# A change to a kernel

A Trainium2 kernel in raw Bass. Each change is traced through the code before it is run; then its result is given, and at the end why.

## The inputs

From the reference program:

~~~python
kernel_name = 'mk_xattn_ffn_d4_seqx_r8_0f51ea'
~~~

The reference program's inputs, by name, type and shape:

~~~text
x: float32 [32, 64, 128]
ctx_1024: float32 [32, 64, 128]
mask_BxS2_bf1: bool [32, 64]
mask_BxSxS2_bk0: bool [32, 64, 64]
L0_xattn_Wq: float32 [128, 128]
L0_xattn_bq: float32 [128]
L0_xattn_Wk: float32 [128, 128]
L0_xattn_bk: float32 [128]
L0_xattn_Wv: float32 [128, 128]
L0_xattn_bv: float32 [128]
L0_xattn_Wo: float32 [128, 128]
L0_xattn_bo: float32 [128]
L0_ffn_w1: float32 [128, 512]
L0_ffn_b1: float32 [512]
L0_ffn_w2: float32 [512, 128]
L0_ffn_b2: float32 [128]
L1_xattn_ln_gamma: float32 [128]
L1_xattn_ln_beta: float32 [128]
L1_xattn_w_q: float32 [128, 1024]
L1_xattn_w_kv: float32 [128, 2048]
L1_xattn_w_out: float32 [1024, 128]
L1_xattn_b_out: float32 [128]
L1_xattn_gate: float32 [1]
L1_ffn_router_w: float32 [128, 14]
L1_ffn_router_b: float32 [14]
L1_ffn_shared_w1: float32 [2, 128, 128]
L1_ffn_shared_b1: float32 [2, 128]
L1_ffn_shared_w2: float32 [2, 128, 128]
L1_ffn_shared_b2: float32 [2, 128]
L1_ffn_routed_w1: float32 [14, 128, 128]
L1_ffn_routed_b1: float32 [14, 128]
L1_ffn_routed_w2: float32 [14, 128, 128]
L1_ffn_routed_b2: float32 [14, 128]
L2_xattn_Wg: float32 [128, 8]
L2_xattn_bg: float32 [8]
L2_xattn_W1: float32 [8, 128, 512]
L2_xattn_b1: float32 [8, 512]
L2_xattn_W2: float32 [8, 512, 128]
L2_xattn_b2: float32 [8, 128]
L2_ffn_w_router: float32 [8, 128]
L2_ffn_w_gate: float32 [8, 352, 128]
L2_ffn_w_up: float32 [8, 352, 128]
L2_ffn_w_down: float32 [8, 128, 352]
L3_xattn_Wq: float32 [128, 128]
L3_xattn_Wk: float32 [128, 128]
L3_xattn_Wv: float32 [128, 128]
L3_xattn_Wo: float32 [128, 128]
L3_ffn_w_gate: float32 [384, 128]
L3_ffn_w_up: float32 [384, 128]
L3_ffn_w_down: float32 [128, 384]
~~~

## The kernel

This version passes the check below. Parts that the changes do not touch are left out, as marked.

~~~python
from contextlib import ExitStack
import concourse.bass as bass
from concourse import mybir
ALU = mybir.AluOpType
ACT = mybir.ActivationFunctionType
F32 = mybir.dt.float32
F32R = mybir.dt.float32r
U8 = mybir.dt.uint8
U32, I32 = mybir.dt.uint32, mybir.dt.int32
AX = mybir.AxisListType.X
P = 128
B, S, D = 32, 64, 128
TOK = B * S
NT = TOK // P
GT = 4
NG = NT // GT
GW = GT * P
H = 16
HP = H // 2
TILE = P
NTILE = 2 * TOK // TILE + 7
NB = NTILE + 1
CH = 8
NCH = 2 * NT // CH
EPS = 1e-5
NEG = -1.0e30
ROUND = 1.5 * 2.0 ** 23
def live(t):
    return not isinstance(t, int) or 0 <= t < NT
def past(t, k):
    return not isinstance(t, int) or t >= k
def before_end(t, k):
    return not isinstance(t, int) or t < NT - k
def pipeline(eng, step, lo, hi, end, first=0):
    for n in range(first, lo):
        step(n, n % 2)
    with eng.Fori(lo, hi - 1, 2) as i:
        step(i, lo % 2)
        step(i + 1, (lo + 1) % 2)
    for n in range(hi, end):
        step(n, n % 2)
class Layer:
    def __init__(self):
        self.tensor = self.vector = self.scalar = self.gpsimd = self.sync = None
        self.done = None
def tile_of(x, t):
    return x[:, bass.ds(t, 1), :].rearrange("p a d -> p (a d)")
def columns(x, t, n):
# ... lines 49 to 54 stand in the diff
    def __call__(self, n):
        return self.sem, self.base + n
CONTINUED = {"routed_hidden_in_psum": "hidden_in_psum", "routed_hidden": "h_ready", "routed_y_in_psum": "y_in_psum",
             "routed_weights_high": "w_high_ready", "routed_weights_split": "w_split", "routed_combined": "combined",
             "routed_rows_turned": "xnT_in_psum", "routed_rows_split": "xnT_ready", "routed_y": "on_ready",
             "x_max": "x1_ready", "rows_max": "mx_ready", "rows_turned": "sm_ready", "one_max": "rc_ready",
             "max_spread": "tmp_ready", "scale_set": "gates_chain", "inv_set": "logits_ready",
             "by_gated_set": "logits_in_psum", "o_inverse": "x_plus_norm", "gate_up_in_psum": "routed_rows_high",
             "gate_up_here": "routed_silu", "gate_up_max": "routed_w_turned"}
class Shared:
    def __init__(self, nc, ctx):
        self.nc, self.ctx, self.counted = nc, ctx, {}
    def sb(self, name, shape, dt=F32):
        return self.ctx.enter_context(self.nc.sbuf_tensor(name, shape, dt))
    def ps(self, name, shape, dt=F32):
        return self.ctx.enter_context(self.nc.psum_tensor(name, shape, dt))
    def sem(self, name):
        return self.ctx.enter_context(self.nc.semaphore(name))
    def counted_semaphore(self, name, total):
        if not total:
            return Signal(None, 0)
        name = CONTINUED.get(name, name)
        sem, base = self.counted.get(name) or (self.sem(name), 0)
        self.counted[name] = (sem, base + total)
        return Signal(sem, base)
class Norm:
    def __init__(self, sh, sb, tag, m, kind="norm"):
        self.st, self.mv = sb(f"{tag}_stats", [P, 2, 6]), sb(f"{tag}_meanvar", [P, 2, 2])
        self.ve, self.rs = sb(f"{tag}_vareps", [P, 2, 1]), sb(f"{tag}_rstd", [P, 2, 1])
        self.stats_chain = sh.counted_semaphore(f"{kind}_stats_chain", 2 * NT)
        self.var_ready = sh.counted_semaphore(f"{kind}_var_ready", NT)
        self.rstd_ready = sh.counted_semaphore(f"{kind}_rstd_ready", NT)
        self.nhalf, self.passed = m.nhalf, m.passed
    def stats(self, dve, x, t, p):
        if past(t, 2):
            dve.wait_ge(*self.rstd_ready(t - 1))
        dve.bn_stats(self.st[:, p, :], x).then_inc(self.stats_chain.sem, 1)
        dve.wait_ge(*self.stats_chain(2 * t + 1))
        apart(dve, self)
        dve.bn_aggr(self.mv[:, p, :], self.st[:, p, :]).then_inc(self.stats_chain.sem, 1)
        dve.wait_ge(*self.stats_chain(2 * t + 2))
        dve.tensor_scalar(self.ve[:, p, :], self.mv[:, p, 1:2], EPS, None, ALU.add).then_inc(self.var_ready.sem, 1)
    def rstd(self, pool, t, p, applied):
        pool.wait_ge(*self.var_ready(t + 1))
        if past(t, 2):
            pool.wait_ge(*applied(t - 1))
        pool.tensor_tensor(self.rs[:, p, :], self.ve[:, p, :], self.nhalf[:, :], ALU.pow).then_inc(self.rstd_ready.sem, 1)
    def apply(self, dve, out, x, t, p):
        dve.wait_ge(*self.rstd_ready(t + 1))
        return dve.tensor_scalar(out, x, self.mv[:, p, 0:1], self.rs[:, p, 0:1], ALU.subtract, ALU.mult)
class NormAll:
    def __init__(self, sh, m, split):
        self.seen = sh.counted_semaphore("all_stats", NT)
        self.aggregated = sh.counted_semaphore("all_aggregated", NT)
        self.var_ready = sh.counted_semaphore("all_var_ready", NG)
        self.rstd_ready = sh.counted_semaphore("all_rstd_ready", NG)
        self.xn_ready = sh.counted_semaphore("all_xn_ready", NG)
        self.xnT_ps = sh.counted_semaphore("all_xnT_in_psum", NG)
        self.xnT_ready = sh.counted_semaphore("all_xnT_ready", NG)
        self.split_ready = sh.counted_semaphore("all_xnT_split", NG if split else 0)
        self.m, self.split = m, split
        self.bank = m.banks[0]
        self.route = None
    def tile_stats(self, dve, t):
        out = self.m.stats[:, bass.ds(t, 1), :].rearrange("p o s -> p (o s)")
        dve.bn_stats(out, tile_of(self.m.X, t)).then_inc(self.seen.sem, 1)
    def stats(self, dve, g, seen=False):
        m = self.m
        ts = slice(g * GT, (g + 1) * GT)
        if not seen:
            for t in range(g * GT, (g + 1) * GT):
                self.tile_stats(dve, t)
        self.aggregate(dve, g)
    def aggregate(self, dve, g):
        m = self.m
        ts = slice(g * GT, (g + 1) * GT)
        dve.wait_ge(*self.seen(g * GT + GT))
        for t in range(g * GT, (g + 1) * GT):
            dve.bn_aggr(m.meanvar[:, t, :], m.stats[:, t, :]).then_inc(self.aggregated.sem, 1)
        dve.wait_ge(*self.aggregated(g * GT + GT))
# ... lines 135 to 149 left out
    def turn(self, pe, g):
# ... lines 151 to 153 left out
        for i in range(GT):
            tr = pe.transpose(self.bank[:, i * P:(i + 1) * P], self.m.xn[:, g * GT + i, :], self.m.ident[:, :])
        tr.then_inc(self.xnT_ps.sem, 1)
    def evacuate(self, act, g):
        act.wait_ge(*self.xnT_ps(g + 1))
        cols = slice(g * GW, (g + 1) * GW)
# ... lines 160 to 162 left out
    def low_part(self, pool, g):
        pool.wait_ge(*self.xnT_ready(g + 1))
        cols = slice(g * GW, (g + 1) * GW)
        hi, lo = self.split
        pool.tensor_tensor(lo[:, cols], self.m.XNT[:, cols], hi[:, cols], ALU.subtract).then_inc(self.split_ready.sem, 1)
def small_head_attention(sh, m, tag, start, w, bias):
# ... lines 169 to 172 left out
    with ExitStack() as scope:
        def sb(name, shape, dt=F32):
            return scope.enter_context(nc.sbuf_tensor(f"{tag}_{name}", shape, dt))
# ... lines 176 to 189 left out
    J0, J1 = m.banks[0], m.banks[1]
# ... lines 191 to 197 left out
    k_ps, k_ready, kexp_ready = signal("k_in_psum", NT), signal("k_ready", NT), signal("kexp_ready", NT)
# ... lines 199 to 207 left out
    def tensor(pe):
        m.begin(pe, start)
        pe.wait_ge(*m.weights0)
        def turn_x(t, p):
# ... lines 212 to 214 left out
            else:
                pe.wait_ge(*k_ready(1))
            pe.transpose(J0[:, 0:P], xn[:, p, :], m.ident[:, :]).then_inc(xnT_ps.sem, 1)
# ... lines 218 to 229 left out
        def keys(t, p):
            if past(t, 1):
                pe.wait_ge(*xnT_ready(t))
            pe.matmul(J0[:, 0:P], w["k"], columns(m.ctxT, t, P), start=True, stop=True).then_inc(k_ps.sem, 1)
        wv = w["v"].rearrange("p (c u d) -> p c u d", u=2, d=dh)
        def values(t, p):
# ... lines 236 to 238 left out
            for b in range(2):
                for u in range(2):
                    mm = pe.matmul(J1[u * S:(u + 1) * S, b * S:(b + 1) * S], ctx1[:, p, b * S:(b + 1) * S],
                                   wv[:, :, u, :], start=True, stop=True)
            mm.then_inc(v_ps.sem, 1)
        def turn_probs(t, p):
# ... lines 245 to 247 left out
            for c in range(HP):
                tr = pe.transpose(pP[:, c // 4, c % 4 * P:c % 4 * P + P],
                                  prob[:, p, 2 * c:2 * c + 2, :].rearrange("p h k -> p (h k)"), m.ident[:, :])
                if c % 4 == 3:
                    tr.then_inc(probT_ps.sem, 1)
        def turn_out(t, p):
# ... lines 254 to 256 left out
            pe.transpose(J2[:, 0:P], on[:, p, :], m.ident[:, :]).then_inc(oT_ps.sem, 1)
        def queries(t, p, last=False):
            pe.wait_ge(*xnT_ready(t + 1))
            if not last:
                pe.wait_ge(*k_ready(t + 2))
# ... lines 262 to 297 left out
    def scalar(act):
# ... lines 299 to 305 left out
        def values(t, p):
# ... lines 307 to 311 left out
            for u in range(2):
                rows = slice(u * S, (u + 1) * S)
                act.activation(vbd[rows, p, :, u::2, 0:dh], J1[rows, 0:P].rearrange("p (b c d) -> p b c d", b=2, d=dh),
                               ACT.Copy).then_inc(v_ready.sem, 1)
        def step(n, p):
# ... lines 317 to 322 left out
            if live(n):
# ... lines 324 to 326 left out
                evac(kT[:, p, :], J0[:, 0:P], k_ps, t + 1, k_ready, bias["k"])
# ... lines 328 to 351 left out
    def gpsimd(pool):
# ... lines 353 to 359 left out
        def step(n, p):
            if live(n + 1):
                norm.rstd(pool, n + 1, 1 - p, xn_ready)
            if live(n):
                t = n
                pool.wait_ge(*k_ready(t + 1))
# ... lines 366 to 375 left out
                pool.tensor_copy(ctx1[:, p, :], columns(m.ctxT, t, P)).then_inc(ctx1_ready.sem, 1)
# ... lines 377 to 430 left out
class AheadOfAttention:
    def __init__(self, sh, m, w, store):
# ... lines 433 to 435 left out
        self.k_ps, self.k_ready = sh.counted_semaphore("k_in_psum", NG), sh.counted_semaphore("k_ready", NG)
        self.v_ps, self.v_ready = sh.counted_semaphore("v_in_psum", NG), sh.counted_semaphore("v_ready", NG)
    def keys(self, pe):
        m = self.m
        pe.wait_ge(*m.turns.ready(3 * m.turns.E))
        for g in range(NG):
            pe.matmul(m.banks[2 + g], self.w["k"], m.ctxT[:, g * GW:(g + 1) * GW], start=True, stop=True
                      ).then_inc(self.k_ps.sem, 1)
    def keep_keys(self, act):
        for g in range(NG):
            act.wait_ge(*self.k_ps(g + 1))
            act.activation(self.kT[:, g * GW:(g + 1) * GW], self.m.banks[2 + g], ACT.Copy).then_inc(self.k_ready.sem, 1)
    def values(self, pe):
        m = self.m
        wv = self.w["v"].rearrange("p (c u d) -> p c u d", u=2, d=D // H)
        for g in range(NG):
# ... lines 452 to 455 left out
            for i in range(GT):
                for b in range(2):
                    at = (g * GT + i) * P + b * S
                    for u in range(2):
                        mm = pe.matmul(m.banks[6 + g % 2][u * S:(u + 1) * S, i * P + b * S:i * P + (b + 1) * S],
                                       m.ctxT[:, at:at + S], wv[:, :, u, :], start=True, stop=True)
# ... lines 462 to 467 left out
def prepared_attention(sh, m, tag, masks, w, ahead):
# ... lines 469 to 472 left out
    with ExitStack() as scope:
        def sb(name, shape, dt=F32):
            return scope.enter_context(nc.sbuf_tensor(f"{tag}_{name}", shape, dt))
# ... lines 476 to 486 left out
    L.norm = norm
    pS, pP, pO, J2 = (m.pair0, m.wide[0]), m.wide[1], m.banks[6], m.banks[7]
    free = m.all_written["E3"]
    signal = sh.counted_semaphore
    vones = signal("vones_set", 5)
    q_ps, q_all = signal("q_in_psum", NG), signal("q_ready", NG)
    qT_ready, kexp_ready, vbd_ready = signal("ctx1_ready", NT), signal("kexp_ready", NT), signal("vbd_filled", 2 * NT)
    scores_ready, mx_ready, sub_ready = signal("scores_ready", NT), signal("max_chain", NT), signal("sub_ready", NT)
    prob_ready, probT_ps, probT_ready = signal("prob_ready", NT), signal("probT_in_psum", 2 * NT), signal("probT_ready", 2 * NT)
    o_ps, rc_chain, on_ready = signal("o_in_psum", NT), signal("rc_chain", 2 * NT), signal("on_ready", NT)
    oT_ps, oT_ready, out_ps = signal("oT_in_psum", NT), signal("oT_ready", NT), signal("out_in_psum", NT)
    x_done = signal("x_done", NT)
    L.done = x_done(NT)
    LO, HI, END = 7, NT - 1, NT + 5
    def tensor(pe):
        pe.wait_ge(*free)
        pe.wait_ge(*masks)
        def queries(g):
            norm.turn(pe, g)
            pe.wait_ge(*norm.xnT_ready(g + 1))
            if g >= 2:
                pe.wait_ge(*q_all(g - 1))
            pe.matmul(m.banks[6 + g % 2], w["q"], m.XNT[:, g * GW:(g + 1) * GW], start=True, stop=True
                      ).then_inc(q_ps.sem, 1)
        def scores(t, p):
            pe.wait_ge(*qT_ready(t + 1))
            pe.wait_ge(*kexp_ready(t + 1))
            if past(t, 2):
                pe.wait_ge(*sub_ready(t - 1))
            apart(pe, m)
            for u in range(2):
                pe.matmul(pS[p][:, u, :].rearrange("p (h k) -> p h k", k=S), m.hidden_square[:, :],
                          m.hidden_keys[:, bass.ds(t, 1), :].broadcast_to([P, HP, S]), start=True, stop=False,
                          skip_group_check=True)
            for b in range(2):
                for u in range(2):
                    rows = slice(u * S, (u + 1) * S)
                    mm = pe.matmul(pS[p][b * S:(b + 1) * S, u, :], qT[rows, p, b * S:(b + 1) * S],
                                   kexp[rows, p, b].rearrange("p h k -> p (h k)"), start=False, stop=True,
                                   skip_group_check=True)
            mm.then_inc(scores_ready.sem, 1)
        def turn_out(t, p):
            pe.wait_ge(*on_ready(t + 1))
            if past(t, 1):
                pe.wait_ge(*oT_ready(t))
            pe.transpose(J2[:, 0:P], on[:, p, :], m.ident[:, :]).then_inc(oT_ps.sem, 1)
        def weigh_values(t, p):
            pe.wait_ge(*probT_ready(2 * t + 2))
            pe.wait_ge(*vbd_ready(2 * t + 2))
            if past(t, 1):
                pe.wait_ge(*on_ready(t))
            for c in range(HP):
                for b in range(2):
                    mm = pe.matmul(pO[b * S:(b + 1) * S, c * 18:c * 18 + 18], probT[:, p, c, b * S:(b + 1) * S],
                                   vbd[:, p, b, 2 * c:2 * c + 2, :].rearrange("p h d -> p (h d)"),
                                   start=True, stop=True)
            mm.then_inc(o_ps.sem, 1)
        def project(t, p):
            pe.wait_ge(*oT_ready(t + 1))
            if past(t, 1):
                pe.wait_ge(*x_done(t))
            pe.matmul(J2[:, P:2 * P], oT[:, p, :], w["o"], start=True, stop=True).then_inc(out_ps.sem, 1)
        def turn_probs(t, p):
            pe.wait_ge(*prob_ready(t + 1))
            if past(t, 1):
                pe.wait_ge(*probT_ready(2 * t))
            for c in range(HP):
                tr = pe.transpose(pP[:, c // 4, c % 4 * P:c % 4 * P + P],
                                  prob[:, p, 2 * c:2 * c + 2, :].rearrange("p h k -> p (h k)"), m.ident[:, :])
                if c % 4 == 3:
                    tr.then_inc(probT_ps.sem, 1)
        def step(n, p):
            q = 1 - p
            if live(n):
                scores(n, p)
            if live(n - 3):
                turn_out(n - 3, q)
            if live(n - 2):
                weigh_values(n - 2, p)
            if live(n - 3):
# ... lines 567 to 573 stand in the diff
        scores(1, 1)
        queries(3)
        pe.wait_ge(*q_all(NG))
        turn_probs(0, 0)
        pipeline(pe, step, LO, HI, END, 2)
    def scalar(act):
        def queries(g):
            norm.evacuate(act, g)
            act.wait_ge(*q_ps(g + 1))
            act.activation(m.XNT[:, g * GW:(g + 1) * GW], m.banks[6 + g % 2], ACT.Copy).then_inc(q_all.sem, 1)
        def values(t, p):
            if past(t, 2):
                act.wait_ge(*o_ps(t - 1))
            for u in range(2):
                rows = slice(u * S, (u + 1) * S)
                act.activation(vbd[rows, p, :, u::2, 0:dh],
                               ahead.v[rows, bass.ds(t, 1), :, :].rearrange("p o b (c d) -> p (o b) c d", d=dh),
                               ACT.Copy).then_inc(vbd_ready.sem, 1)
        def exps(t, p):
            act.wait_ge(*sub_ready(t + 1))
            pr = prob[:, p].rearrange("p h k -> p (h k)")
            act.activation(pr, pr, ACT.Exp, scale=scale).then_inc(prob_ready.sem, 1)
        def step(n, p):
            q = 1 - p
            if live(n - 3):
                t = n - 3
                act.wait_ge(*oT_ps(t + 1))
                if past(t, 2):
                    act.wait_ge(*out_ps(t - 1))
                act.activation(oT[:, q, :], J2[:, 0:P], ACT.Copy).then_inc(oT_ready.sem, 1)
            if live(n - 1):
                values(n - 1, q)
            if live(n - 1):
                t = n - 1
                if past(t, 2):
                    act.wait_ge(*o_ps(t - 1))
                for half in range(2):
                    act.wait_ge(*probT_ps(2 * t + half + 1))
                    act.activation(probT[:, q, 4 * half:4 * half + 4, :].rearrange("p c q -> p (c q)"), pP[:, half, :],
                                   ACT.Copy).then_inc(probT_ready.sem, 1)
            if live(n):
                exps(n, p)
        for g in range(3):
            queries(g)
        act.wait_ge(*vones(5))
        exps(0, 0)
        queries(3)
        pipeline(act, step, LO, HI, END, 1)
    def gpsimd(pool):
        pool.wait_ge(*free)
        pool.memset(vbd[:, :, :, :, :].rearrange("p a b h d -> p (a b h d)"), 0.0).then_inc(vones.sem, 1)
        for u in range(2):
            for a in range(2):
                pool.wait_ge(*vones(1 + 2 * u + a))
                pool.memset(vbd[u * S:(u + 1) * S, a, :, u::2, dh:dh + 1], 1.0).then_inc(vones.sem, 1)
        pool.wait_ge(*vones(5))
        pool.wait_ge(*ahead.k_ready(NG))
        def spread_keys(t, p):
            if past(t, 2):
                pool.wait_ge(*scores_ready(t - 1))
            for b in range(2):
                kk = ahead.kT[:, bass.ds(t * P + b * S, S)].rearrange("p (o k) -> p o k", o=1)
                ke = pool.tensor_tensor(kexp[:, p, b], kk.broadcast_to([P, HP, S]),
                                        m.hmask[:, :].rearrange("p (h o) -> p h o", o=1).broadcast_to([P, HP, S]),
                                        ALU.mult)
            ke.then_inc(kexp_ready.sem, 1)
        def queries(t, p):
            pool.wait_ge(*q_all(t // GT + 1 if isinstance(t, int) and t < LO else NG))
            pool.tensor_copy(qT[:, p, :], columns(m.XNT, t, P)).then_inc(qT_ready.sem, 1)
        def step(n, p):
            if live(n):
                spread_keys(n, p)
                queries(n, p)
        for t in range(2):
            spread_keys(t, t)
        for g in range(3):
            norm.rstd(pool, g)
        for t in range(2):
            queries(t, t)
        norm.rstd(pool, 3)
# ... lines 654 to 660 left out
        after = m.norm_after[tag]
# ... lines 662 to 701 left out
def wide_head_attention(sh, m, tag, start, w):
# ... lines 703 to 706 left out
    with ExitStack() as scope:
        def sb(name, shape, dt=F32):
            return scope.enter_context(nc.sbuf_tensor(f"{tag}_{name}", shape, dt))
# ... lines 710 to 726 left out
    J0, J1 = m.banks[0], m.banks[1]
# ... lines 728 to 737 left out
    k_ps, k_ready = signal("k_in_psum", 2 * NT), signal("k_ready", 2 * NT)
# ... lines 739 to 750 left out
    def tensor(pe):
        m.begin(pe, start)
        pe.wait_ge(*m.dispatch.owner_ready(1))
        def keys(t, p):
            for j in range(2):
                if past(t, 1):
                    pe.wait_ge(*q_ready(2 * t - 1 + j))
                for c in range(4):
                    cc = 4 * j + c
                    mm = pe.matmul((J1, J0)[j][:, c * P:(c + 1) * P], w["k"][:, cc * P:(cc + 1) * P],
                                   columns(m.ctxT, t, P), start=True, stop=True)
                mm.then_inc(k_ps.sem, 1)
        def values(t, p):
            pe.wait_ge(*ctx1_ready(t + 1))
            wv = w["v"].rearrange("p (c u d) -> p c u d", u=2, d=dh)
            for b in range(2):
                if before_end(t, 2):
                    pe.wait_ge(*k_ready(2 * t + b + 5))
# ... lines 769 to 772 left out
                for u in range(2):
                    mm = pe.matmul((J1, J0)[b][u * S:(u + 1) * S, :], ctx1[:, p, b * S:(b + 1) * S], wv[:, :, u, :],
                                   start=True, stop=True)
                mm.then_inc(v_ps.sem, 1)
        def turn_x(t, p):
# ... lines 778 to 780 left out
            else:
                pe.wait_ge(*k_ready(2 * t + 2))
            pe.transpose(J0[:, 0:P], xn[:, p, :], m.ident[:, :]).then_inc(xnT_ps.sem, 1)
        def queries(t, p):
            pe.wait_ge(*xnT_ready(t + 1))
            for j in range(2):
                if j == 0:
                    if past(t, 2):
                        pe.wait_ge(*v_ready(2 * t - 3))
                    else:
                        pe.wait_ge(*k_ready(2 * t + 1))
                for c in range(4):
                    cc = 4 * j + c
                    mm = pe.matmul((J1, J0)[j][:, c * P:(c + 1) * P], w["q"][:, cc * P:(cc + 1) * P], xnT[:, p, :],
                                   start=True, stop=True)
                mm.then_inc(q_ps.sem, 1)
        def scores(t, p):
            pe.wait_ge(*q_ready(2 * t + 2))
            pe.wait_ge(*k_ready(2 * t + 2))
# ... lines 800 to 809 left out
        def turn_probs(t, p):
# ... lines 811 to 815 left out
            for c in range(HP):
                tr = pe.transpose(pP[:, c // 4, c % 4 * P:c % 4 * P + P],
                                  prob[:, p, 2 * c:2 * c + 2, :].rearrange("p h k -> p (h k)"), m.ident[:, :])
# ... lines 819 to 833 left out
        def turn_out(t, p):
# ... lines 835 to 839 left out
            for c in range(HP):
                tr = pe.transpose(pP[:, c // 4, c % 4 * P:c % 4 * P + P], on[:, p, c * P:(c + 1) * P], m.ident[:, :])
# ... lines 842 to 874 left out
    def scalar(act):
        m.begin(act, start)
        def step(n, p):
# ... lines 878 to 893 left out
            if live(n - 1):
# ... lines 895 to 897 left out
                for j in range(2):
                    act.wait_ge(*q_ps(2 * t + j + 1))
                    act.activation(qT[:, q, 4 * j:4 * j + 4, :].rearrange("p c q -> p (c q)"), (J1, J0)[j],
# ... lines 901 to 909 left out
            if live(n):
# ... lines 911 to 913 left out
                for j in range(2):
                    act.wait_ge(*k_ps(2 * t + j + 1))
                    act.activation(kT[:, p, 4 * j:4 * j + 4].rearrange("p c b k -> p (c b k)"), (J1, J0)[j],
                                   ACT.Copy).then_inc(k_ready.sem, 1)
# ... lines 918 to 924 left out
    def gpsimd(pool):
        m.begin(pool, start)
        def context(t, p):
            if past(t, 2):
                pool.wait_ge(*v_ps(2 * t - 2))
            pool.tensor_copy(ctx1[:, p, :], columns(m.ctxT, t, P)).then_inc(ctx1_ready.sem, 1)
# ... lines 931 to 945 left out
    def vector(dve):
        m.begin(dve, start)
        def step(n, p):
# ... lines 949 to 992 left out
            if live(n - 2):
# ... lines 994 to 996 left out
                for b in range(2):
                    dve.wait_ge(*v_ps(2 * t + b + 1))
                    dve.tensor_copy(v[:, p, b].rearrange("p c d -> p (c d)"), (J1, J0)[b]).then_inc(v_ready.sem, 1)
# ... lines 1000 to 1011 left out
def experts(sh, m, tag, start, spec):
    nc = sh.nc
    E, C, gated, router, ER = spec["E"], spec["C"], spec.get("gated"), spec.get("router"), spec.get("ER", 0)
# ... lines 1015 to 1019 left out
    with ExitStack() as scope:
        def sb(name, shape, dt=F32):
            return scope.enter_context(nc.sbuf_tensor(f"{tag}_{name}", shape, dt))
# ... lines 1023 to 1026 left out
        h = sb("h", [P, 2, C, GW])
        if gated:
            sg = sb("sg", [P, 2, GW])
# ... lines 1030 to 1038 left out
    J0, J1 = m.banks[0], m.banks[1]
    norm = NormAll(sh, m, (XH, XL))
    xn, XNT, xn_ready, xnT_ready = m.xn, m.XNT, norm.xn_ready, norm.xnT_ready
    begun, after, beside = spec.get("begun", 0), spec.get("then_norm"), spec.get("beside")
    ring = m.banks[2:6]
    pair = [m.banks[2:4], m.banks[4:6], [J0, J1]]
    Y = [m.banks[6], m.banks[7]]
# ... lines 1046 to 1091 left out
    def y_bank(e, g):
        return (Y + [J0, J1])[g] if four and not has(e, 1) else Y[g % 2]
# ... lines 1094 to 1136 left out
    def route(pe, g):
        of = m.ctxT if router == "ctx" else XNT
        if router == "x":
            pe.wait_ge(*xnT_ready(g + 1))
        for t in range(g * GT, (g + 1) * GT):
            mm = pe.matmul(J1[:, t * ER:(t + 1) * ER], of[:, t * P:(t + 1) * P], spec["wr"], start=True, stop=True)
# ... lines 1143 to 1145 left out
    def tensor(pe):
# ... lines 1147 to 1151 left out
        if beside:
            for g in range(NG):
                beside.logit_products(pe, J1, m.ctxT, spec["beside_wr"], g)
# ... lines 1155 to 1163 left out
        def turn_weights(e, p):
            pe.wait_ge(*w_loaded[p](loads(e, p)))
            for k in range(3):
# ... lines 1167 to 1172 left out
                for c in range(C):
                    tr = pe.transpose((J0, J1, J0)[k][:, c * P:(c + 1) * P], raw[:, p, k, c * P:(c + 1) * P],
                                      m.ident[:, :])
# ... lines 1176 to 1178 left out
        def one(e, p):
# ... lines 1180 to 1189 left out
            def first(g):
                cols = slice(g * GW, (g + 1) * GW)
# ... lines 1192 to 1206 left out
            def second(e, p, g):
                u = NG * e + g
                if beside and g == 0:
                    beside.rank_products(pe, J1)
# ... lines 1211 to 1221 left out
            def between(g):
                if beside and g in (1, 2):
                    for j in range(2 * g - 2, 2 * g):
                        beside.table_products(pe, J1, j)
# ... lines 1226 to 1238 left out
        def middle():
# ... lines 1240 to 1244 left out
            for j in range(E * NT // P):
                tr = pe.transpose(J0[:, j * P:(j + 1) * P], gv[:, j * P:(j + 1) * P], m.ident[:, :])
            tr.then_inc(gT_ps.sem, 1)
            pe.wait_ge(*gT_ready(1))
            for g in range(NG):
# ... lines 1250 to 1252 left out
                pe.matmul(J1[:, :], gT[:, g * GT // R, :], b2sel[:, lo:lo + GT, :].rearrange("p t d -> p (t d)"),
                          start=True, stop=True).then_inc(b2_ps.sem, 1)
        over_experts(pe, one, middle)
    def scalar(act):
# ... lines 1257 to 1265 left out
        def turned(e, p):
            for k in range(3):
# ... lines 1268 to 1271 left out
                act.activation(dst, (J0, J1, J0)[k][:, 0:C * P], ACT.Copy).then_inc(w_turned.sem, 1)
# ... lines 1273 to 1304 left out
        if beside:
            beside.table(act, J1)
# ... lines 1307 to 1320 left out
    def gpsimd(pool):
# ... lines 1322 to 1348 left out
        if beside:
            for j in range(NCH):
                beside.owners(pool, j)
    def vector(dve):
# ... lines 1353 to 1373 left out
        if router:
            dve.wait_ge(*lg_ps(NG))
            lg = J1[:, 0:NT * ER].rearrange("p (t e) -> p t e", e=ER)
# ... lines 1377 to 1409 left out
        if beside:
            beside.choose(dve, J1, spec["beside_br"])
# ... lines 1412 to 1420 left out
        def one(e, p):
# ... lines 1422 to 1433 left out
            def second(e, p, g):
                u = NG * e + g
                if beside and g == 0:
                    beside.slots(dve, J1)
# ... lines 1438 to 1464 left out
        def middle():
            if router and spec.get("b2"):
                dve.wait_ge(*combined(NG * (E - 2) - 1))
                for g in range(NG):
                    dve.wait_ge(*b2_ps(g + 1))
                    xg = m.X[:, g * GT:(g + 1) * GT, :].rearrange("p t d -> p (t d)")
                    dve.tensor_tensor(xg, xg, J1[:, :], ALU.add).then_inc(b2_added.sem, 1)
# ... lines 1472 to 1475 left out
class Dispatch:
    def __init__(self, sh, m, tag, E, like=None):
        self.m, self.E = m, E
        signal = sh.counted_semaphore
        if like is None:
# ... lines 1481 to 1483 left out
            self.both, self.upto, self.ahead = (sb(f"route_{k}", [P, E, NT]) for k in ("both", "upto", "ahead"))
# ... lines 1485 to 1494 left out
        else:
            self.logits, self.first, self.second, self.work, self.at = (
                like.logits, like.first, like.second, like.work, like.at)
            self.both, self.upto, self.ahead = like.both, like.upto, like.ahead
# ... lines 1499 to 1506 left out
        self.blk_ready = signal("route_is_block_ready", NCH)
        self.ab_ready, self.ab_used = signal("route_ab_ready", NCH), signal("route_ab_used", NCH)
# ... lines 1509 to 1529 left out
    def choose(self, dve, bank, br):
# ... lines 1531 to 1547 left out
        dve.tensor_tensor(self.ahead[:, :, :], self.upto[:, :, :], self.both[:, :, :], ALU.subtract
# ... lines 1549 to 1560 left out
    def rank_products(self, pe, bank):
# ... lines 1562 to 1565 left out
        pe.matmul(bank[:, 0:NT * E], self.m.ones[:, :], one(self.ahead), start=False, stop=True, skip_group_check=True)
# ... lines 1567 to 1616 left out
    def table_products(self, pe, bank, j):
        p = j % 2
        pe.wait_ge(*self.ab_ready(j + 1))
        for k in range(CH):
            mm = pe.matmul(bank[:, 0:NB], self.Bm[:, p, k, :], self.A[:, p, k, :], start=j == 0 and k == 0,
                           stop=j == NCH - 1 and k == CH - 1, skip_group_check=True)
        mm.then_inc(self.ab_used.sem, 1)
    def table(self, act, bank):
        act.wait_ge(*self.ab_used(NCH))
# ... lines 1626 to 1647 left out
class TurnedWeights:
# ... lines 1649 to 1654 left out
    def begin(self, raw, src, bank, ident):
        self.raw, self.src, self.bank, self.ident = raw, src, bank, ident
# ... lines 1657 to 1659 left out
        p, raw = e % 2, self.raw
        if e == 0:
            sp.wait_ge(*self.zeroed(1))
        if e >= 2:
            sp.wait_ge(*self.in_psum(3 * e - 3))
        for k in range(2):
            src = self.src[k][e]
            sp.dma_start(raw[:, p, k, 0:2 * P].rearrange("p (c h) -> p c h", h=P),
                         src[0:2 * P, :].rearrange("(c p) h -> p c h", p=P)).then_inc(self.raw_here[p].sem, 16)
            sp.dma_start(raw[0:96, p, k, 2 * P:3 * P], src[2 * P:352, :]).then_inc(self.raw_here[p].sem, 16)
        sp.dma_start(raw[:, p, 2, 0:352], self.src[2][e]).then_inc(self.raw_here[p].sem, 16)
    def turn(self, pe, q):
        e, k = q // 3, q % 3
        pe.wait_ge(*self.raw_here[e % 2](80 * (e // 2 + 1)))
        if q >= 1:
            pe.wait_ge(*self.ready(q))
        for c in range(self.C):
            tr = pe.transpose(self.bank[:, c * P:(c + 1) * P], self.raw[:, e % 2, k, c * P:(c + 1) * P], self.ident)
        tr.then_inc(self.in_psum.sem, 1)
    def keep(self, act, q):
        e, k = q // 3, q % 3
        n = self.C * P
        dst = self.last[:, e, :, :].rearrange("p c d -> p (c d)") if k == 2 else self.first[:, e, k * n:(k + 1) * n]
        act.wait_ge(*self.in_psum(q + 1))
        act.activation(dst, self.bank[:, 0:n], ACT.Copy).then_inc(self.ready.sem, 1)
def dispatched_experts(sh, m, tag, start, spec):
    nc = sh.nc
    E, C, gated, disp = spec["E"], spec["C"], spec.get("gated"), spec["dispatch"]
    W1, W2, back, turns = spec["w1"], spec["w2"], spec["back"], spec.get("turns")
    L = Layer()
    with ExitStack() as scope:
        def sb(name, shape, dt=F32):
            return scope.enter_context(nc.sbuf_tensor(f"{tag}_{name}", shape, dt))
        xg, XT = sb("rows", [P, 4, D]), sb("XT", [P, 2, TILE])
        h, y = sb("h", [P, 2, C, TILE]), sb("y", [P, 3, D])
        WE = sb("weights", [P, 2, W1.shape[2]])
        if gated:
            sg = sb("sg", [P, 2, C, TILE])
        if turns:
            turns.begin(sb("raw", [P, 2, 3, 3 * P]), spec["turn_from"], m.banks[5], m.ident[:, :])
    norm = NormAll(sh, m, None) if gated else NormRows(sh, m)
    xn_ready = norm.xn_ready
    T, Y, J1 = m.banks[0:2], m.banks[6:8], m.banks[1]
    rows, yrows = m.rows_dram, m.y_dram
    signal = sh.counted_semaphore
    def uses(n, k):
        return (NTILE + n - 1 - k) // n
    rows_stored = signal("routed_rows_stored", 16 * NG)
    x_here = [signal(f"routed_rows_here{k}", 16 * uses(4, k)) for k in range(4)]
    xT_ps, xT_ready = signal("routed_rows_turned", NTILE), signal("routed_rows_split", NTILE)
    a_ps, h_ready, s_ready = signal("routed_hidden_in_psum", (2 if gated else 1) * NTILE), signal("routed_hidden", NTILE), signal("routed_silu", NTILE if gated else 0)
    w_ready = signal("routed_weights_ready", NTILE)
    y_ps, y_out = signal("routed_y_in_psum", NTILE), signal("routed_y", NTILE)
    y_sent = [signal(f"routed_y_sent{k}", 16 * uses(3, k)) for k in range(3)]
    y_here = [signal(f"routed_y_here{g}", 32) for g in range(NG)]
    taken, combined = signal("routed_first_taken", NT), signal("routed_combined", NG)
    L.done = combined(NG)
    m.all_written[tag] = y_out(NTILE)
    L.norm = norm
    m.split_free, m.weights_here = [], []
    def turned_at(n):
        return n - 2 if turns and 0 <= n - 2 < 3 * turns.E else None
    def sync(sp):
        for g in range(NG):
            sp.wait_ge(*xn_ready(g + 1))
            sp.dma_start(rows[g * GW:(g + 1) * GW, :].rearrange("(t p) d -> p t d", p=P),
                         m.xn[:, g * GT:(g + 1) * GT, :]).then_inc(rows_stored.sem, 16)
        m.begin(sp, start)
        if turns:
            for e in range(turns.E):
                turns.load(sp, e)
        for k in range(3):
            sp.wait_ge(*y_sent[k](16 * uses(3, k)))
        for g in range(NG):
            for k in range(2):
                at = k * TOK + g * GW
                sp.dma_start(back[:, k, g * GT:(g + 1) * GT, :],
                             yrows[at:at + GW, :].rearrange("(t p) d -> p t d", p=P)).then_inc(y_here[g].sem, 16)
    def tensor(pe):
        if spec.get("late"):
# ... lines 1740 to 1752 stand in the diff
        pe.wait_ge(*disp.expert_ready(1))
        pe.wait_ge(*spec["weights_here"])
        def turn(i):
            pe.wait_ge(*x_here[i % 4](16 * (i // 4 + 1)))
            if i >= 2:
                pe.wait_ge(*xT_ready(i - 1))
            pe.transpose(T[i % 2][:, 0:P], xg[:, i % 4, :], m.ident[:, :]).then_inc(xT_ps.sem, 1)
        def products(out, p, k0):
            for c in range(C):
                mm = pe.matmul(out[:, c * P:(c + 1) * P], WE[:, p, (k0 + c) * P:(k0 + c + 1) * P], XT[:, p, :],
                               start=True, stop=True)
            mm.then_inc(a_ps.sem, 1)
        def first(i):
            p = i % 2
            pe.wait_ge(*xT_ready(i + 1))
            pe.wait_ge(*w_ready(i + 1))
            if gated:
                if i >= 2:
                    pe.wait_ge(*h_ready(i - 1))
                products(m.banks[2 + p], p, 0)
                products(m.banks[4 + p], p, C)
            else:
                if i >= 3:
                    pe.wait_ge(*h_ready(i - 2))
                products(m.banks[2 + i % 3], p, 0)
        def second(i):
            p = i % 2
            e = pe.value_load(disp.expert[0:1, i:i + 1], min_val=0, max_val=E - 1)
            pe.wait_ge(*h_ready(i + 1))
            if i >= 2:
                pe.wait_ge(*y_out(i - 1))
            for c in range(C):
                mm = pe.matmul(Y[p][:, 0:P], h[:, p, c, :],
# ... lines 1786 to 1791 stand in the diff
            if i + 1 < NTILE:
                turn(i + 1)
            if i >= 1:
                second(i - 1)
            if turned_at(i) is not None:
                turns.turn(pe, turned_at(i))
        second(NTILE - 1)
    def scalar(act):
        if spec.get("late"):
            spec["late"].scalar(act)
        if gated:
            m.ahead.keep_keys(act)
            for g in range(NG):
                norm.evacuate(act, g)
            m.ahead.keep_values(act)
            disp.table(act, J1)
        m.begin(act, start)
        act.wait_ge(*disp.expert_ready(1))
        def rows_turned(i):
            act.wait_ge(*xT_ps(i + 1))
            if i >= 2:
                act.wait_ge(*a_ps(2 * i - 2))
            act.activation(XT[:, i % 2, :], T[i % 2][:, 0:P], ACT.Copy).then_inc(xT_ready.sem, 1)
        def weights(i):
            e = act.value_load(disp.expert[0:1, i:i + 1], min_val=0, max_val=E - 1)
            if i >= 2:
                act.wait_ge(*a_ps(2 * i - 2))
            act.activation(WE[:, i % 2, :], W1[:, bass.ds(e, 1), :].rearrange("p o f -> p (o f)"), ACT.Copy).then_inc(w_ready.sem, 1)
        def silu(i):
            p = i % 2
            act.wait_ge(*a_ps(2 * i + 1))
            if i >= 2:
                act.wait_ge(*h_ready(i - 1))
            act.activation(sg[:, p, :, :].rearrange("p c s -> p (c s)"), m.banks[2 + p][:, 0:C * P], ACT.Silu
                           ).then_inc(s_ready.sem, 1)
        def hidden(i):
            p = i % 2
            e = act.value_load(disp.expert[0:1, i:i + 1], min_val=0, max_val=E - 1)
            act.wait_ge(*a_ps(i + 1))
            if i >= 2:
                act.wait_ge(*y_ps(i - 1))
            for c in range(C):
                ac = act.activation(h[:, p, c, :], m.banks[2 + i % 3][:, c * P:(c + 1) * P], spec["func"],
                                    bias=spec["b1"][:, bass.ds(e * C + c, 1)])
            ac.then_inc(h_ready.sem, 1)
        if gated:
            act.wait_ge(*spec["weights_here"])
            weights(0)
            rows_turned(0)
            for i in range(NTILE):
                if i + 1 < NTILE:
                    weights(i + 1)
                silu(i)
                if i + 1 < NTILE:
                    rows_turned(i + 1)
            disp.gate_exps(act)
        else:
            for i in range(NTILE):
                hidden(i)
                if turned_at(i) is not None:
                    turns.keep(act, turned_at(i))
    def gpsimd(pool):
        for g in range(NG):
            norm.rstd(pool, g)
        if gated:
            for j in range(NCH):
                disp.owners(pool, j)
        m.begin(pool, start)
        if turns:
            turns.zero(pool)
        pool.wait_ge(*disp.token_ready(1))
        pool.wait_ge(*rows_stored(16 * NG))
        def fetch(i):
            if i >= 4:
                pool.wait_ge(*xT_ps(i - 3))
            pool.indirect_dma_start(out=xg[:, i % 4, :], out_offset=None, in_=rows[:, :],
                                    in_offset=bass.IndirectOffsetOnAxis(ap=disp.token_of[:, i:i + 1], axis=0)
                                    ).then_inc(x_here[i % 4].sem, 16)
        def send(i):
            pool.wait_ge(*y_out(i + 1))
            if i == 0:
                pool.wait_ge(*disp.place_ready(1))
            pool.indirect_dma_start(out=yrows[:, :], in_=y[:, i % 3, :], in_offset=None,
                                    out_offset=bass.IndirectOffsetOnAxis(ap=disp.place_of[:, i:i + 1], axis=0)
# ... lines 1876 to 1883 left out
    def vector(dve):
        norm.apply(dve, NG - 1)
        if gated:
            disp.choose(dve, J1, None)
            disp.slots(dve, J1)
            for j in range(NCH):
                disp.places(dve, j)
            disp.experts_of_tiles(dve)
            disp.indices(dve)
        m.begin(dve, start)
        dve.wait_ge(*disp.expert_ready(1))
# ... lines 1895 to 1899 left out
        def weights(i):
            e = dve.value_load(disp.expert[0:1, i:i + 1], min_val=0, max_val=E - 1)
# ... lines 1902 to 1913 left out
        def output(i):
            if not gated:
                e = dve.value_load(disp.expert[0:1, i:i + 1], min_val=0, max_val=E - 1)
# ... lines 1917 to 1940 left out
        disp.gates(dve)
        dve.wait_ge(*disp.gate_ready(1))
        after = m.norm_after[tag]
        for g in range(NG):
            dve.wait_ge(*y_here[g](32))
            for k in range(2):
                if k:
                    dve.wait_ge(*taken(g * GT + GT))
                for t in range(g * GT, (g + 1) * GT):
                    st = dve.scalar_tensor_tensor(out=m.X[:, t, :], in0=back[:, k, t, :], scalar=disp.gate[:, k, t:t + 1],
# ... lines 1951 to 1960 left out
def quantised_ffn(sh, m, tag, start, w):
# ... lines 1962 to 1966 left out
    with ExitStack() as scope:
        def sb(name, shape, dt=F32):
            return scope.enter_context(nc.sbuf_tensor(f"{tag}_{name}", shape, dt))
        G, U, SG = (sb(name, [P, K, GW]) for name in ("gate", "up", "sig"))
# ... lines 1971 to 1974 left out
    J0, J1 = m.banks[0], m.banks[1]
# ... lines 1976 to 2005 left out
    def tensor(pe):
# ... lines 2007 to 2010 left out
        def spread_max(r):
            pe.wait_ge(*rows_max(r + 1))
            pe.transpose(J0[0:1, 0:P], a1[:, r:r + 1], m.ident[:, :]).then_inc(turned.sem, 1)
            pe.wait_ge(*one_max(r + 1))
            pe.matmul(J1[:, 0:1], m.ones[0:1, :], b1[0:1, r:r + 1], start=True, stop=True).then_inc(spread_ps.sem, 1)
        spread_max(X_)
        def gate_up(g):
            pe.wait_ge(*x_q(g + 1))
            for j in range(2 * C):
                if not isinstance(g, int) or g >= 1:
                    pe.wait_ge(*gu_here(2 * C * g - 2 * C + j + 1))
                pe.matmul(m.banks[2 + j], w["gu"][:, j * P:(j + 1) * P], columns(XNT, g, GW), start=True,
# ... lines 2023 to 2086 left out
    def vector(dve):
# ... lines 2088 to 2097 left out
        def find_scale(r, src, seen, count, by=1.0 / QMAX):
# ... lines 2099 to 2103 left out
            dve.tensor_scalar(scale[:, r:r + 1], J1[:, 0:1], by, 1e-12, ALU.mult, ALU.max).then_inc(scale_set.sem, 1)
# ... lines 2105 to 2109 left out
        def quantise_x(n):
            if isinstance(n, int) and n >= NG:
                pass
            else:
                dve.tensor_scalar(columns(XNT, n, GW), columns(XNT, n, GW), inv[:, X_:X_ + 1], ROUND, ALU.mult,
                                  ALU.add).then_inc(x_a.sem, 1)
            if not isinstance(n, int) or n >= 1:
                dve.wait_ge(*x_a(n))
                quantise(dve, columns(XNT, n - 1, GW), X_).then_inc(x_q.sem, 1)
# ... lines 2119 to 2175 left out
def late_preparation(sh, m, ins, load):
# ... lines 2177 to 2192 left out
    def vector(dve, n):
# ... lines 2194 to 2200 left out
        if n == 2:
            dve.tensor_scalar(m.hidden_keys[:, :, :], m.valid[:, :, :], -1.0, 1.0, ALU.mult, ALU.add).then_inc(mask_set, 1)
            dve.tensor_scalar(m.hidden_square[:, :], m.ident[:, :], NEG, None, ALU.mult).then_inc(mask_set, 1)
# ... lines 2204 to 2222 left out
    def tensor(pe):
        for k in range(4):
            tr = pe.transpose(m.banks[0][:, k * P:(k + 1) * P], w3_raw[:, k, :], m.ident[:, :])
        tr.then_inc(turned_ps, 1)
        pe.wait_ge(chain, 7)
        for k in range(3):
            if k >= 1:
                pe.wait_ge(turned, k)
            for c in range(C):
                tr = pe.transpose(m.banks[1 - k % 2][:, c * P:(c + 1) * P], q[:, k, c * P:(c + 1) * P], m.ident[:, :])
# ... lines 2233 to 2244 left out
def build(nc, ins, out, which=tuple(range(8))):
    ctx = ExitStack()
    with ctx:
# ... lines 2248 to 2253 left out
        m.ctxT = sb("ctxT", [P, TOK])
# ... lines 2255 to 2258 left out
        m.ident = sb("ident", [P, P])
# ... lines 2260 to 2266 left out
        m.banks = [psum[:, i, :] for i in range(8)]
# ... lines 2268 to 2405 left out
        makers[6] = lambda st: prepared_attention(sh, m, "A3", masks_set, w3, m.ahead)
# ... lines 2407 to 2415 left out
        for k in which:
            if k == 5:
                m.ahead = AheadOfAttention(sh, m, w3, e2_first)
# ... lines 2419 to 2439 left out
        def _(sp):
# ... lines 2441 to 2460 left out
        def _(pool):
            pool.memset(m.ident[:, :], 0.0).then_inc(consts, 1)
# ... lines 2463 to 2465 left out
            pool.affine_select(out=m.ident[:, :], in_=m.ident[:, :], compare_op=ALU.not_equal, fill=1.0,
# ... lines 2467 to 2503 left out
        def _(pe):
            pe.wait_ge(consts, 4)
            for g in range(NG):
# ... lines 2507 to 2509 left out
                for i in range(4):
                    tr = pe.transpose(m.banks[g % 2][:, i * P:(i + 1) * P], ctx_raw[:, 4 * g + i, :], m.ident[:, :])
                tr.then_inc(turned_ps, 1)
            pe.wait_ge(bias_loaded, 48)
            pe.transpose(m.banks[2][:, 0:3], rows0[:, :], m.ident[0:3, 0:3]).then_inc(turned_ps, 1)
# ... lines 2515 to 2518 left out
            pe.transpose(m.banks[2][:, 0:nrow], rows[0:nrow, :], m.ident[0:nrow, 0:nrow]).then_inc(turned_ps, 1)
            pe.wait_ge(rows_set, 1)
            pe.transpose(m.banks[3][:, 0:NT], rows_f[:, :], m.ident[0:NT, 0:NT]).then_inc(rows_ps, 1)
# ... lines 2522 to 2524 left out
        def _(act):
# ... lines 2526 to 2529 left out
            for g in range(NG):
                act.wait_ge(turned_ps, g + 1)
                act.activation(m.ctxT[:, g * GW:(g + 1) * GW], m.banks[g % 2], ACT.Copy).then_inc(turned, 1)
# ... lines 2533 to 2542 left out
        def _(dve):
# ... lines 2544 to 2575 left out
~~~

## The check

Each version is built for the chip and then run in the instruction-level simulator with its race detector on. The run must end, and the outputs must be finite and agree with the reference within bounds. A version can fail by a data race, a semaphore race, a deadlock, NaN or inf, wrong values, a read of memory that it has not written, or a refusal by the build. The simulator fills memory that was never written with NaN and refuses most reads of bytes that still belong to an earlier tile.

## Change 1, to the kernel above

~~~diff
--- before.py
+++ after.py
@@ -49,6 +49,9 @@
     return x[:, bass.ds(t * n, n)]
 def apart(eng, m):
     eng.sem_inc(m.passed, 1)
+def idle_products(pe, m, n):
+    for _ in range(n):
+        pe.matmul(m.banks[4], m.ident[:, :], m.ctxT[:, 0:GW], start=True, stop=True)
 class Signal:
     def __init__(self, sem, base):
         self.sem, self.base = sem, base
@@ -567,7 +570,9 @@
                 project(n - 3, q)
             if live(n - 1):
                 turn_probs(n - 1, q)
+        idle_products(pe, m, 12)
         queries(0)
+        idle_products(pe, m, 2)
         queries(1)
         scores(0, 0)
         queries(2)
@@ -1740,13 +1745,19 @@
             spec["late"].tensor(pe)
         if gated:
             m.ahead.keys(pe)
+            pe.wait_ge(*m.ahead.k_ready(NG))
+            idle_products(pe, m, 8)
             for g in range(NG):
+                idle_products(pe, m, (0, 2, 2, 0)[g])
                 norm.turn(pe, g)
                 pe.wait_ge(*norm.xnT_ready(g + 1))
                 disp.logit_products(pe, J1, m.XNT, spec["wr"], g)
+            idle_products(pe, m, 5)
             disp.rank_products(pe, J1)
             m.ahead.values(pe)
             for j in range(NCH):
+                if j:
+                    idle_products(pe, m, 2)
                 disp.table_products(pe, J1, j)
             pe.wait_ge(*disp.owner_ready(1))
         m.begin(pe, start)
@@ -1786,6 +1797,7 @@
                                W2[:, bass.ds(e, 1), c, :].rearrange("p o d -> p (o d)"),
                                start=c == 0, stop=c == C - 1)
             mm.then_inc(y_ps.sem, 1)
+        idle_products(pe, m, 6 if gated else 12)
         turn(0)
         for i in range(NTILE):
             first(i)
~~~

### Trace

1. The diff, in order.
 - New `idle_products(pe, m, n)`: n matmuls, `m.ident` stationary, `m.ctxT[:, 0:GW]` moving, into `m.banks[4]`, with no increment.
 - `prepared_attention.tensor`: 12 before `queries(0)`, 2 before `queries(1)`.
 - Gated `dispatched_experts.tensor`: a PE wait on `m.ahead.k_ready(NG)`, then 8; 0, 2, 2, 0 around the norm turns; 5 before `rank_products`; 2 before each `table_products` with j = 1..3.
 - Both kinds of dispatched layer: 6 or 12 before `turn(0)`.

2. Is the instruction legal? K = 128, M = 128, N = GW = 4·128 = 512 fp32 = 2048 bytes, exactly one bank. `ident` is `sb("ident", [P, P])` and `ctxT` is `sb("ctxT", [P, TOK])`, both F32 by the default of `sb`. Both operands are in SBUF and the output in PSUM. `start=True, stop=True` leaves no accumulation open. This closes.

3. Are the operands written first? `ident` is set on the pool under `consts`, and PE opens with `pe.wait_ge(consts, 4)`. `ctxT` is filled by ACT under `turned`; PE's own `keys` reads all its columns before the gated products, and routed or attention layers read it earlier. The printed lines show no later write to `ctxT`. The allocations at 2255 to 2405, where an alias could stand, are left out.

4. Does the new wait hang? `keys` issues g = 0..3 with four increments of `k_ps`. ACT runs `keep_keys` first in its gated part and waits `k_ps(1)` to `k_ps(4)`, which PE has already issued. The four `k_ready` increments need nothing later from PE. `late.tensor` and `late.scalar` both stand before this part. The wait is met.

5. Can different increments meet that wait? `k_ready` is a counted semaphore with a base, so the target is base + 4. The increments printed in the attentions and in `keep_keys` are ACT's. The next attention only waits on `ahead.k_ready(NG)` and adds none. This closes.

6. Do the 8 products overwrite keys? `keys` puts g = 2 into bank 2+2 = 4. ACT reads it with `act.activation(self.kT..., self.m.banks[2 + g])`, then increments. Waiting for all four places every read before the idle writes. Without that wait there would be a conflict; the new line closes it.

7. Is an earlier layer still reading bank 4 there? The layer with turns uses `m.banks[2 + i % 3]`, so i = 2, 5, ... land in bank 4 and ACT's `hidden` reads them. PE's `second(i)` waits `h_ready(i + 1)` up to `second(NTILE - 1)`, with NTILE = 2·2048/128 + 7 = 39. All those reads precede the gated part. Turned weights use bank 5.

8. Accumulations in the gated preparation: `table_products` starts once at j = 0, k = 0 and stops at j = 3, k = 7, in bank 1. The Trainium skill's PSUM page says `first_mm` clears the bits of the bank that holds its output only, so bank 4 does not disturb bank 1. Norm turns use bank 0; `values` uses banks 6 and 7. The interleavings leave those sums intact.

9. Before `turn(0)`, gated: PE writes bank 4, later `products(m.banks[4 + p], p, C)` at i = 0 writes it again. Both are PE writes, and the Trainium skill's TensorE page says matmuls start and complete in program order. No reader stands between, since `silu` waits `a_ps`, which idle products do not increment.

10. Before `turn(0)`, ungated: is the preceding `experts` layer done with `ring = m.banks[2:6]`? PE passes `m.begin(pe, start)` and `disp.expert_ready(1)` before this point. `first(2)` already targets bank 4 without a bank-specific wait, but comes later than the idle writes, so that alone does not close it. If `start` is the earlier layer's `L.done`, its combined results depend on the hidden reads. The body of `m.begin` and the `experts` waits are left out; no printed reader of bank 4 is shown loose. `late.tensor` prints banks 0 and 1 only; its lines 2233 to 2244 are left out.

11. Attention A3: `free` is E3's `y_out(NTILE)`. PE has by then waited on every `h_ready`, so the gated layer's bank 4 readers are done. The first probability product comes in `turn_probs(0, 0)`, after all 14 idle products; `probT` is read only after `probT_ps`. `queries` uses banks 5, 6 and 7. If `wide[1]` holds bank 4, its first content is still written after the idle data. A `ctxT` alias with the DMA target `back` would matter here, but none is printed.

12. Weighing: no fault follows from the printed lines. The riskiest access is the first group of 8 writes onto bank 4 after `keys`, closed by `pe.wait_ge(*m.ahead.k_ready(NG))`. What remains is the unseen handover into the ungated layer and possible reuse of `ctxT`. The forecast is a pass.

Verdict before the run: it passes the check (chance of passing: 86 in 100).

### Result

The version passed the check. It also gave the right result on a Trainium2 chip.

## Why change 1 passed

A near version deadlocked:

~~~text
DeadlockException: Deadlock detected!
simulate(): machine quiescent with 12 timeline(s) still parked — deadlock:
  The program has branches, so an instruction said to be still to come may never run.
  Core 0: ACT is stuck at I-11308 (Activation, kernel.py:1631): route_ab_used (Sem129) is 6 and must be >= 8. Everything found on this core that adds to it has run; PE I-6338 (Matmult, kernel.py:1626) is the last in program order.
[cut]
~~~

From that version to this one:

~~~diff
--- before.py
+++ after.py
@@ -1756,7 +1756,8 @@
             disp.rank_products(pe, J1)
             m.ahead.values(pe)
-            disp.table_products(pe, J1, 0)
-            idle_products(pe, m, 4)
-            disp.table_products(pe, J1, 1)
+            for j in range(NCH):
+                if j:
+                    idle_products(pe, m, 2)
+                disp.table_products(pe, J1, j)
             pe.wait_ge(*disp.owner_ready(1))
         m.begin(pe, start)
~~~

The idle products had to be threaded between the table products without losing a chunk. Here NT = 16, so NCH = 2·16/8 = 4. PE now runs `for j in range(NCH):` with two idle products before j = 1, 2, 3, and each `disp.table_products(pe, J1, j)` still ends in `mm.then_inc(self.ab_used.sem, 1)`. ACT's `act.wait_ge(*self.ab_used(NCH))` gets its four increments, and the accumulation in bank 1 gets both its first `start` and its last `stop`.

The near version called only j = 0 and j = 1. The message gives `route_ab_used` as 6 where 8 is needed. This fits a counted semaphore continued from an earlier dispatch: base 4, two increments instead of four. ACT stays at the table wait, and PE's later wait on `owner_ready` likely parks too.

The other sharp place is bank 4, which holds keys group 2. `pe.wait_ge(*m.ahead.k_ready(NG))` puts ACT's copy before the idle writes. Removing that wait is not run. The deciding rule, one increment per counted chunk, comes from the code and the message.

The trace in hindsight. The forecast was right. Step 6 closes the main new overwrite, and steps 4 and 5 close its wait. Step 8 runs the table loop to "j = 3, k = 7", the correct four chunks, but only for the accumulation: it never matches the increments of `ab_used` to ACT's `ab_used(NCH)`, the place where the near version broke.

Step 9 rests on `silu`, which reads `m.banks[2 + p]`; the reader of the gated bank 4 products stands in left-out lines. Steps 3, 10 and 11 leave open a `ctxT` alias, the handover into the ungated layer and the place of `wide[1]`. The pass shows no such fault in the simulator, and the stated chip run gave the right result.

To carry over. When filler matmuls are put between the chunks of a counted PE loop, count the chunk increments against the consumer's wait, semaphore base included, and check that the filler's PSUM bank has been read out first.
